# A change to a kernel

A Trainium2 kernel in Tile. Each change is traced through the code before it is run; then its result is given, and at the end why.

## The inputs

From the reference program:

~~~python
kernel_name = 'mk_seq_preln_d1_jaxref_r4_da95c1'
_drawn_inputs = setup_inputs
def setup_inputs(seed: int=0):
    np.random.seed(seed)
    _w = jnp.asarray
    def _L0_attn_setup():
        import jax, jax.numpy as jnp
        import numpy as np
        B, S, D = (4, 512, 256)
        key = jax.random.key(seed)
        k1, k2, k3, k4 = jax.random.split(key, 4)
        x = jax.random.normal(k1, (B, S, D), dtype=jnp.float32)
        Qw = jax.random.normal(k2, (D, D), dtype=jnp.float32) / 40
        Kw = jax.random.normal(k3, (D, D), dtype=jnp.float32) / 40
        Vw = jax.random.normal(k4, (D, D), dtype=jnp.float32) / 40
        return {'x': x, 'Qw': Qw, 'Kw': Kw, 'Vw': Vw}
    _L0_attn_in = _L0_attn_setup()
    def _L0_ffn_setup():
        import jax, jax.numpy as jnp
        import numpy as np
        D_IN, D_H, D_OUT = (256, 256, 256)
        D_MOE = 1024
        N_EXPERTS = 8
        TOP_K = 2
        key = jax.random.key(seed)
        ks = jax.random.split(key, 10)
        s = lambda d: 1.0 / np.sqrt(d)
        x = jax.random.normal(ks[0], (2, 512, D_IN), dtype=jnp.float32)
        W_in = jax.random.normal(ks[1], (D_IN, D_H), dtype=jnp.float32) * s(D_IN)
        b_in = jnp.zeros((D_H,), jnp.float32)
        W_gate = jax.random.normal(ks[2], (D_H, N_EXPERTS), dtype=jnp.float32) * s(D_H)
        b_gate = jnp.zeros((N_EXPERTS,), jnp.float32)
        W1 = jax.random.normal(ks[3], (N_EXPERTS, D_H, D_MOE), dtype=jnp.float32) * s(D_H)
        b1 = jnp.zeros((N_EXPERTS, D_MOE), jnp.float32)
        W2 = jax.random.normal(ks[4], (N_EXPERTS, D_MOE, D_H), dtype=jnp.float32) * s(D_MOE)
        b2 = jnp.zeros((N_EXPERTS, D_H), jnp.float32)
        W_out = jax.random.normal(ks[5], (D_H, D_OUT), dtype=jnp.float32) * s(D_H)
        b_out = jnp.zeros((D_OUT,), jnp.float32)
        return {'x': x, 'W_in': W_in, 'b_in': b_in, 'W_gate': W_gate, 'b_gate': b_gate, 'W1': W1, 'b1': b1, 'W2': W2, 'b2': b2, 'W_out': W_out, 'b_out': b_out}
    _L0_ffn_in = _L0_ffn_setup()
    _d = {'L0_attn_x': _L0_attn_in['x'], 'L0_attn_Qw': _L0_attn_in['Qw'], 'L0_attn_Kw': _L0_attn_in['Kw'], 'L0_attn_Vw': _L0_attn_in['Vw'], 'L0_ffn_W_in': _L0_ffn_in['W_in'], 'L0_ffn_b_in': _L0_ffn_in['b_in'], 'L0_ffn_W_gate': _L0_ffn_in['W_gate'], 'L0_ffn_b_gate': _L0_ffn_in['b_gate'], 'L0_ffn_W1': _L0_ffn_in['W1'], 'L0_ffn_b1': _L0_ffn_in['b1'], 'L0_ffn_W2': _L0_ffn_in['W2'], 'L0_ffn_b2': _L0_ffn_in['b2'], 'L0_ffn_W_out': _L0_ffn_in['W_out'], 'L0_ffn_b_out': _L0_ffn_in['b_out']}
    _x0 = _d['L0_attn_x']
    _d['L0_attn_x'] = jax.random.normal(jax.random.fold_in(jax.random.key(seed), 1), (1, 4096, 256), dtype=_x0.dtype)
    del _x0
    return _d
def setup_inputs(seed=0):
    import zlib
    import numpy as np
    out = dict(_drawn_inputs(seed))
    spreads = {'L0_ffn_b_in': (0.0, 0.1),
     'L0_ffn_b_gate': (0.0, 0.1),
     'L0_ffn_b1': (0.0, 0.1),
     'L0_ffn_b2': (0.0, 0.1),
     'L0_ffn_b_out': (0.0, 0.1)}
    factors = {}
    for name, (base, spread) in spreads.items():
        noise = np.random.default_rng([zlib.crc32(name.encode()), seed]).standard_normal(out[name].shape)
        drawn = base * np.exp(spread * noise) if base else spread * noise
        out[name] = jnp.asarray(drawn.astype(out[name].dtype))
    for name, factor in factors.items():
        out[name] = (out[name] * factor).astype(out[name].dtype)
    return out
~~~

## The kernel

This version passes the check below. Parts that the changes do not touch are left out, as marked.

~~~python
from contextlib import ExitStack
from functools import partial
import concourse.bass as bass
import concourse.tile as tile
from concourse import mybir
from concourse.bass import ds, ts
from concourse.masks import make_identity, make_upper_triangular
from concourse._compat import with_exitstack
F32 = mybir.dt.float32
I32 = mybir.dt.int32
AF = mybir.ActivationFunctionType
ALU = mybir.AluOpType
AX = mybir.AxisListType
SP = mybir.EngineType.SP
P = 128
EPS = 1e-5
MASKED = -1e38
TB = 512
QB = 256
NS = 24
SB = 256
SH = 128
TOPK = 2
SQ = 32
USUAL = 13
BETWEEN = 6
KT = VT = 8
@with_exitstack
def preln_attention_moe_kernel(
    ctx: ExitStack,
    tc: tile.TileContext,
# ... lines 32 to 38 left out
    b_gate: bass.AP,
    W1: bass.AP,
    b1: bass.AP,
    W2: bass.AP,
    b2: bass.AP,
    W_out: bass.AP,
    b_out: bass.AP,
    out: bass.AP,
):
    nc = tc.nc
    _, S, D = x.shape
    NE, _, FF = W1.shape
    NT = S // P
    NB = S // TB
    TPB = TB // P
    ND = D // P
    NF = FF // P
    QSCALE = 1.0 / D**0.5
    R = S + SB
    NBLK = (TOPK * S - NE * (SB - SH)) // SB
    NHALF = (TOPK * S - NE) // SH + NE - NBLK * (SB // SH)
    NONE = TOPK * S
    NFULL = -((NE * (SB - 1) - TOPK * (S - TB)) // SB)
    SU = SB // P
    xs = x.rearrange("o (b t p) d -> (o b) p t d", t=TPB, p=P)
    outs = out.rearrange("o (n p) d -> (o n) p d", p=P)
    const = ctx.enter_context(tc.tile_pool(name="const", bufs=1))
    stream = ctx.enter_context(tc.tile_pool(name="stream", bufs=1))
    dram = ctx.enter_context(tc.tile_pool(name="dram", bufs=1, space=bass.MemoryType.DRAM))
    psum = ctx.enter_context(tc.tile_pool(name="psum", bufs=1, space=bass.MemoryType.PSUM))
    def ps_mm(name):
        return psum.tile([P, TB], F32, tag="mm", name=name, bufs=4)
    def ps_tr(name):
        return psum.tile([P, TB], F32, tag="tr", name=name, bufs=2)
    def ps_o(name):
        return psum.tile([P, TB], F32, tag="o", name=name, bufs=2)
    rows = dram.tile([TOPK * (S + P), D], F32, name="rows")
    slots = dram.tile([NE * R, 1], I32, name="slots")
    bias1 = dram.tile([NE * P, NF], F32, name="bias1")
    parts = dram.tile([TOPK * S, D], F32, name="parts")
    xb = [stream.tile([P, TPB, D], F32, tag=f"x{b}", name=f"x{b}") for b in range(NB)]
    def load_square(w, name, queue=nc.sync):
        t = const.tile([P, ND, w.shape[1]], F32, tag=name, name=name)
        queue.dma_start(out=t, in_=w.rearrange("(c p) e -> p c e", p=P))
        return t
    def load_row(v, name):
        t = const.tile([P, v.shape[0]], F32, tag=name, name=name)
        nc.sync.dma_start(out=t, in_=v.partition_broadcast(P))
        return t
    kw_sb = load_square(Kw, "kw", nc.scalar)
    qw_sb = load_square(Qw, "qw", nc.scalar)
    for j in range(TPB):
        nc.sync.dma_start(out=xb[0][:, j, :], in_=xs[0][:, j, :])
    vw_sb = load_square(Vw, "vw")
    for b in range(1, NB):
        nc.sync.dma_start(out=xb[b], in_=xs[b])
    DG = D + NE
    win_sb = const.tile([P, ND, DG], F32, tag="win", name="win")
    nc.sync.dma_start(out=win_sb[:, :, :D], in_=W_in.rearrange("(c p) e -> p c e", p=P))
    wgate_sb = load_square(W_gate, "wgate")
    wout_sb = load_square(W_out, "wout")
# ... lines 100 to 102 left out
    NBR = NE * NF + ND
    brows = const.tile([NBR, P], F32, tag="brows", name="brows")
    nc.sync.dma_start(out=brows[: NE * NF, :], in_=b1.rearrange("e (f p) -> (e f) p", p=P))
    nc.sync.dma_start(out=brows[NE * NF :, :], in_=b_in.rearrange("(c p) -> c p", p=P))
    ident = const.tile([P, P], F32, tag="ident", name="ident")
    make_identity(nc, ident)
    mask = const.tile([P, P], F32, tag="mask", name="mask")
# ... lines 110 to 119 left out
    ones = const.tile([P, P], F32, tag="ones", name="ones")
    nc.gpsimd.memset(ones, 1.0)
    half = const.tile([P, NT], F32, tag="half", name="half")
    nc.gpsimd.memset(half, -0.5)
    def prepare_biases():
        ptb = ps_tr("pbias")
        nc.tensor.transpose(ptb[:, :NBR], brows, ident[:NBR, :NBR])
        biasT = const.tile([P, NBR], F32, tag="biasT", name="biasT")
        nc.vector.tensor_copy(biasT, ptb[:, :NBR])
        nc.sync.dma_start(
            out=bias1.rearrange("(e p) f -> p e f", p=P),
            in_=biasT[:, : NE * NF].rearrange("p (e f) -> p e f", f=NF),
        )
        winT = piece("winT", ND, D)
        for k in range(ND):
            pt = ps_tr(f"pwin{k}")
            for c in range(ND):
                nc.tensor.transpose(pt[:, ts(c, P)], win_sb[:, c, ts(k, P)], ident)
            nc.vector.tensor_copy(winT[:, k, :], pt[:, :D])
        for c in range(ND):
            pg = ps_o(f"pwg{c}")
            for k in range(ND):
                nc.tensor.matmul(
                    pg[:, :NE],
                    lhsT=winT[:, k, ts(c, P)],
                    rhs=wgate_sb[:, k, :],
                    start=(k == 0),
                    stop=(k == ND - 1),
                )
            nc.vector.tensor_copy(win_sb[:, c, D:], pg[:, :NE])
        binc = piece("binc", ND, P)
        nc.vector.tensor_copy(
            binc, biasT[:, NE * NF :].unsqueeze(2).to_broadcast([P, ND, P])
        )
        pg = ps_o("pbg")
        for k in range(ND):
            nc.tensor.matmul(
                pg[:, :NE],
                lhsT=binc[:, k, :],
# ... lines 159 to 161 left out
            )
        nc.vector.tensor_tensor(bgate_bc, pg[:, :NE], bgate_bc, ALU.add)
    stats = ctx.enter_context(tc.tile_pool(name="stats", bufs=4))
    lns = [
        tuple(
            const.tile([P, NT, w], F32, tag=f"ln{k}{s}", name=f"ln{k}{s}")
# ... lines 168 to 171 left out
    def ln_stats(k, t):
        st = stats.tile([P, 6], F32, tag="bn", name=f"bn{k}_{t}")
        nc.vector.bn_stats(out=st, in_=xb[t // TPB][:, t % TPB, :])
        nc.vector.bn_aggr(out=lns[k][0][:, t, :], in_=st)
    def ln_rstd(k, b):
        s = ts(b, TPB)
        mv, rstd, _ = lns[k]
        nc.gpsimd.tensor_scalar_add(rstd[:, s, 0], mv[:, s, 1], EPS)
        nc.gpsimd.tensor_tensor(rstd[:, s, 0], rstd[:, s, 0], half[:, s], ALU.pow)
    def ln_rows(k, b, pool):
# ... lines 182 to 187 left out
        for j in range(TPB):
            t = b * TPB + j
            z = pool.tile([P, D], F32, tag=f"z{k}", name=f"z{k}_{t}", bufs=TPB)
# ... lines 191 to 195 left out
    def turn(k, b, zs, zT):
        for c in range(ND):
            pt = ps_tr(f"pz{k}_{b}_{c}")
            for j in range(TPB):
                nc.tensor.transpose(pt[:, ts(j, P)], zs[j][:, ts(c, P)], ident)
            nc.vector.tensor_copy(zT[:, c, :], pt)
    share = [const.tile([P, NT], F32, tag=f"share{k}", name=f"share{k}") for k in range(TOPK)]
    seen = const.tile([P, NE], F32, tag="seen0", name="seen0")
    nc.gpsimd.memset(seen, 0.0)
    def enter(b, zs, pool):
        zT = pool.tile([P, ND, TB], F32, tag="z1T", name=f"z1T{b}", bufs=1)
        turn(1, b, zs, zT)
        hr = pool.tile([P, TPB, D], F32, tag="hr", name=f"hr{b}", bufs=1)
        lg = pool.tile([P, TPB, NE], F32, tag="lg", name=f"lg{b}", bufs=2)
        for j in range(TPB):
            ph = ps_mm(f"ph{b}_{j}")
            for c in range(ND):
                nc.tensor.matmul(
                    ph[:, :DG],
                    lhsT=zT[:, c, ts(j, P)],
                    rhs=win_sb[:, c, :],
                    start=(c == 0),
                    stop=(c == ND - 1),
                )
            nc.vector.tensor_tensor(lg[:, j, :], ph[:, D:DG], bgate_bc, ALU.add)
            nc.vector.tensor_tensor(hr[:, j, :], ph[:, :D], bin_bc, ALU.add)
        for k in range(TOPK):
            put = nc.sync.dma_start(
                out=rows[ts(b, TOPK * TB), :].rearrange("(t p k) d -> p t k d", p=P, k=TOPK)[
                    :, :, k, :
                ],
                in_=hr,
            )
            if b == NB - 1:
                tc.add_to_no_dep_group("last", put.ins)
        return lg
    def route(b, lg, seen, pool):
        def small(name, w=1):
            return pool.tile([P, TPB, w], F32, tag=name, name=f"{name}{b}", bufs=2)
        def wide(a):
            return a.to_broadcast([P, TPB, NE])
# ... lines 237 to 258 left out
        now = const.tile([P, NE], F32, tag=f"seen{b + 1}", name=f"seen{b + 1}")
# ... lines 260 to 272 left out
        for k in range(TOPK):
            nc.vector.tensor_tensor(hot[k], hot[k], place, ALU.mult)
            at, ati = small(f"at{k}"), pool.tile(
# ... lines 276 to 301 left out
    attn = ctx.enter_context(tc.tile_pool(name="attn", bufs=1))
    def piece(name, *shape):
        return attn.tile([P, *shape], F32, tag="s", name=name, bufs=NS)
    zT = [attn.tile([P, ND, TB], F32, tag="kt", name=f"zT{b}", bufs=KT) for b in range(NB)]
    vb = [attn.tile([P, TPB, D + 1], F32, tag="v", name=f"v{b}", bufs=VT) for b in range(NB)]
    qk_sb = attn.tile([P, ND, D], F32, tag="qk", name="qk")
    qT = {}
    def prepare_scores():
        wT = {}
        for name, w in (("qwT", qw_sb), ("kwT", kw_sb)):
            wT[name] = attn.tile([P, ND, D], F32, tag=name, name=name)
# ... lines 313 to 329 left out
    def stats0(b):
        for t in range(b * TPB, (b + 1) * TPB):
            ln_stats(0, t)
        ln_rstd(0, b)
    def project(b):
        qT[b] = attn.tile([P, ND, TB], F32, tag="qT", name=f"qT{b}", bufs=2)
# ... lines 336 to 359 left out
    KU = QB // P
    QPB = TB // QB
    def scores(g, between=None):
        b, q = divmod(g, QPB)
        ss, mx = [], None
        top = attn.tile([P, QB], F32, tag="top", name=f"top{g}", bufs=2)
        for c in range(g + 1):
# ... lines 367 to 383 left out
            if c < g:
# ... lines 385 to 387 left out
                else:
                    old = mx
                    mx = attn.tile([P, TB], F32, tag="mx", name=f"mx{g}_{c}", bufs=2)
# ... lines 391 to 404 left out
            for u in range(1, KU):
                nc.vector.tensor_tensor(
                    top[:, u * P :], top[:, u * P :], s[:, u, u * P :], ALU.max
                )
        pt = ps_tr(f"pt{g}")
        for u in range(KU):
            nc.tensor.transpose(pt[:, ts(u, P)], top[:, ts(u, P)], ident)
        m = attn.tile([P, KU], F32, tag="m", name=f"m{g}", bufs=2)
        nc.vector.tensor_reduce(
            m, pt[:, :QB].rearrange("p (u k) -> p u k", k=P), AX.X, ALU.max
        )
        pm = ps_tr(f"pmax{g}")
        for u in range(KU):
            nc.tensor.transpose(pm[:, ts(u, P)], m[:, u : u + 1].to_broadcast([P, P]), ident)
        for c in range(g + 1):
            s = ss[c]
            if c < g:
                nc.vector.tensor_tensor(
                    s, s, pm[:, :QB].unsqueeze(1).to_broadcast([P, KU, QB]), ALU.subtract
                )
                nc.scalar.activation(s, s, AF.Exp)
                continue
            for u in range(KU):
                nc.vector.tensor_tensor(
                    s[:, u, u * P :], s[:, u, u * P :], pm[:, u * P : QB], ALU.subtract
                )
                nc.scalar.activation(s[:, u, u * P :], s[:, u, u * P :], AF.Exp)
        return ss
    def attend(g, ss):
        po = [ps_o(f"po{g}_{u}") for u in range(KU)]
        for c in range(g + 1):
            for k in range(KU):
                kt = c * KU + k
                for u in range(k if c == g else 0, KU):
                    nc.tensor.matmul(
                        po[u][:, : D + 1],
                        lhsT=ss[c][:, k, ts(u, P)],
                        rhs=vb[kt // TPB][:, kt % TPB, :],
                        start=(kt == 0),
                        stop=(kt == g * KU + u),
                    )
        for u in range(KU):
            t = g * KU + u
            rinv = attn.tile([P, 1], F32, tag="rinv", name=f"rinv{t}", bufs=4)
            nc.vector.reciprocal(rinv, po[u][:, D : D + 1])
            xt = xb[t // TPB][:, t % TPB, :]
            nc.vector.scalar_tensor_tensor(
                xt, po[u][:, :D], rinv, xt, ALU.mult, ALU.add
            )
            ln_stats(1, t)
    def plan(k, seen, n, size, spare, taken=None):
        def row8(name, dt=F32):
            return const.tile([P, NE], dt, tag=name + k, name=name + k)
        def table(name, *w, dt=F32):
            return const.tile([P, n, *w], dt, tag=name + k, name=name + k)
        def over_blocks(a):
            return a.unsqueeze(1).to_broadcast([P, n, NE])
        pn = ps_o("pn" + k)
        nc.tensor.matmul(pn[:, :NE], lhsT=ones, rhs=seen, start=True, stop=True)
        count, need = row8("count", I32), row8("need")
        nc.vector.tensor_scalar_add(count, pn[:, :NE], float(spare))
        nc.vector.tensor_single_scalar(
            count, count, size.bit_length() - 1, ALU.arith_shift_right
        )
        nc.vector.tensor_copy(need, count)
        if taken is not None:
            nc.vector.tensor_tensor(need, need, taken, ALU.subtract)
        upto, start = row8("upto"), row8("start")
        nc.vector.tensor_tensor_scan(upto, ones[:, :NE], need, 0.0, ALU.mult, ALU.add)
        nc.vector.tensor_tensor(start, upto, need, ALU.subtract)
        now = row8("now")
        nc.vector.tensor_scalar(now, start, -1.0, float(n), ALU.mult, ALU.add)
        nc.vector.tensor_scalar_max(now, now, 0.0)
        nc.vector.tensor_tensor(now, now, need, ALU.min)
        if taken is not None:
            nc.vector.tensor_tensor(now, now, taken, ALU.add)
            nc.vector.tensor_tensor(start, start, taken, ALU.subtract)
        index = blocks[:, :n].unsqueeze(2)
        grid = table("grid", NE)
        nc.vector.tensor_tensor(
            grid, over_blocks(upto), index.to_broadcast([P, n, NE]), ALU.is_le
        )
        whose, base = table("whose", 1), table("base", 1)
        nc.vector.tensor_reduce(whose, grid, AX.X, ALU.add)
        nc.vector.tensor_scalar_min(whose, whose, float(NE - 1))
        nc.vector.tensor_tensor(
            grid, over_blocks(number), whose.to_broadcast([P, n, NE]), ALU.is_equal
        )
        nc.vector.tensor_tensor(grid, grid, over_blocks(start), ALU.mult)
        nc.vector.tensor_reduce(base, grid, AX.X, ALU.add)
        nc.vector.tensor_tensor(base, index, base, ALU.subtract)
        nc.vector.tensor_scalar(base, base, float(S // size), float(size), ALU.min, ALU.mult)
        nc.vector.scalar_tensor_tensor(base, whose, float(R), base, ALU.mult, ALU.add)
        whose_i, base_i = table("whose_i", dt=I32), table("base_i", dt=I32)
        nc.vector.tensor_copy(whose_i, whose[:, :, 0])
        nc.vector.tensor_copy(base_i, base[:, :, 0])
        total = const.tile([P, 1], I32, tag="total" + k, name="total" + k)
        nc.vector.tensor_copy(total, upto[:, NE - 1 :])
        return whose_i, base_i, now, total
    sure = "whose and base are clamped when they are computed"
    AHEAD = 3
    ALONE = AHEAD + 4
    tables = {}
    work, halves = [], 0
    for n in range(NBLK):
        if n >= ALONE and halves < (n - ALONE + 1) * USUAL // (NBLK - ALONE):
            work.append(("c", halves))
            halves += 1
        work.append(("a", n) if n < NFULL else ("b", n - NFULL))
    more = [("c", m) for m in range(USUAL, NHALF)]
    def fetch_rows(item):
        k, m = item
        su = (SH if k == "c" else SB) // P
        name = f"{k}{m}"
        at = nc.values_load(
            tables[k][1][:1, m : m + 1],
            engines=[SP],
            min_val=0,
            max_val=NE * R - su * P,
            skip_runtime_bounds_check_because=sure,
        )
        slot = const.tile([P, su], I32, tag="slot", name=f"slot_{name}", bufs=10)
        get = nc.sync.dma_start(
            out=slot, in_=slots[ds(at, su * P), :].rearrange("(p u) o -> p (u o)", u=su)
        )
        if k == "a":
            tc.declare_no_dep(get.ins, group="last", reason="full blocks' slots are others")
        h = piece(f"h_{name}", su, D)
        for u in range(su):
            get = nc.gpsimd.indirect_dma_start(
                out=h[:, u, :],
                out_offset=None,
                in_=rows,
                in_offset=bass.IndirectOffsetOnAxis(ap=slot[:, u : u + 1], axis=0),
            )
            if k == "a":
                tc.declare_no_dep(get.ins, group="last", reason="full blocks' rows are others")
        return slot, h
    used = 0
    def fetch_weights(item):
        nonlocal used
        k, m = item
        name, home = f"{k}{m}", used // 2 % 2
        used += 1
        e = nc.values_load(
            tables[k][0][:1, m : m + 1],
            engines=[SP],
            min_val=0,
            max_val=NE - 1,
            skip_runtime_bounds_check_because=sure,
        )
        home, bufs = (("kt", KT), ("v", VT))[home]
        w1, w2 = [], []
        for c in range(ND):
            w1.append(attn.tile([P, FF], F32, tag=home, name=f"w1_{name}_{c}", bufs=bufs))
            nc.sync.dma_start(
                out=w1[c], in_=W1[ds(e, 1), ts(c, P), :].rearrange("o p f -> p (o f)")
            )
        for c in range(2):
            w2.append(
                attn.tile([P, NF // 2, D], F32, tag=home, name=f"w2_{name}_{c}", bufs=bufs)
            )
            nc.sync.dma_start(
                out=w2[c],
                in_=W2[ds(e, 1), ts(c, FF // 2), :].rearrange("o (f p) d -> p (o f) d", p=P),
            )
        c1 = const.tile([P, NF], F32, tag="c1", name=f"c1_{name}", bufs=6)
        nc.sync.dma_start(out=c1, in_=bias1[ds(e * P, P), :])
        c2 = piece(f"c2_{name}", D)
        nc.sync.dma_start(out=c2, in_=b2[ds(e, 1), :].to_broadcast([P, D]))
        return w1, w2, c1, c2
    steady = False
    def pin(done):
        if steady:
            tc.keep_in_program_order(done)
    def squares(to, of):
        for f in range(P // SQ):
            for q in range(P // SQ):
                pin(
                    nc.vector.transpose(
                        to[ts(f, SQ)][..., ts(q, SQ)], of[ts(q, SQ)][..., ts(f, SQ)]
                    )
                )
    def turn_rows(item, h):
        k, m = item
        su = h.shape[1]
        hT = piece(f"hT_{k}{m}", ND, su * P)
        squares(
            hT.rearrange("p c (u s) -> p c u s", u=su),
            h.rearrange("p u (c f) -> p c u f", c=ND),
        )
        return hT
    def hidden(item, got, hT, behind=()):
        k, m = item
        _, _, w1, _, c1, _ = got
        if k == "c":
            for finish in behind:
                finish()
            return hidden_half(f"{k}{m}", w1, c1, hT)
        mid, behind = [], list(behind)
        for f in range(NF):
            if f % 2 == 0:
                mid.append(piece(f"mid_{k}{m}_{f}", 2, SB))
            pm = ps_mm(f"pm_{k}{m}_{f}")
            for c in range(ND):
                pin(
                    nc.tensor.matmul(
                        pm[:, :SB],
                        lhsT=w1[c][:, ts(f, P)],
                        rhs=hT[:, c, :],
                        start=(c == 0),
                        stop=(c == ND - 1),
                    )
                )
            pin(
                nc.scalar.activation(
                    mid[f // 2][:, f % 2, :], pm[:, :SB], AF.Relu, bias=c1[:, f : f + 1]
                )
            )
            if f > 2:
                for finish in behind[:2]:
                    finish()
                behind = behind[2:]
        return [mid[f // 2][:, f % 2, :] for f in range(NF)], ()
    def hidden_half(name, w1, c1, hT):
        raw = attn.tile([P, FF], F32, tag="z1T", name=f"raw_{name}", bufs=1)
        for i in range(FF // TB):
            pm = ps_mm(f"pm_{name}_{i}")
            for c in range(ND):
                pin(
                    nc.tensor.matmul(
                        pm,
                        lhsT=hT[:, c, :],
                        rhs=w1[c][:, ts(i, TB)],
                        start=(c == 0),
                        stop=(c == ND - 1),
                    )
                )
            pin(nc.scalar.copy(raw[:, ts(i, TB)], pm))
        mid = attn.tile([P, NF, P], F32, tag="qT", name=f"mid_{name}", bufs=2)
        squares(mid, raw.rearrange("p (b f) -> p b f", f=P))
        def finish(f):
            pin(
                nc.scalar.activation(
                    mid[:, f, :], mid[:, f, :], AF.Relu, bias=c1[:, f : f + 1]
                )
            )
        return [mid[:, f, :] for f in range(NF)], [partial(finish, f) for f in range(NF)]
    def contribute(item, got, mid):
        k, m = item
        slot, h, _, w2, _, c2 = got
        su = h.shape[1]
        y = piece(f"y_{k}{m}", su, D)
        for u in range(su):
            name = f"pe_{k}{m}_{u}"
            pe = ps_o(name) if u else ps_tr(name)
            for f in range(NF):
                pin(
                    nc.tensor.matmul(
                        pe[:, :D],
                        lhsT=mid[f][:, ts(u, P)],
                        rhs=w2[f // (NF // 2)][:, f % (NF // 2), :],
                        start=(f == 0),
                        stop=(f == NF - 1),
                    )
                )
            pin(nc.vector.tensor_tensor(y[:, u, :], pe[:, :D], c2, ALU.add))
            put = nc.gpsimd.indirect_dma_start(
                out=parts,
                out_offset=bass.IndirectOffsetOnAxis(ap=slot[:, u : u + 1], axis=0),
                in_=y[:, u, :],
                in_offset=None,
                bounds_check=NONE - 1,
                oob_is_err=False,
            )
            tc.declare_no_dep(put.ins, group="parts", reason="assignments are distinct")
            tc.add_to_no_dep_group("parts", put.ins)
    stats0(0)
    ready = prepare_scores()
    first_rows = ln_rows(0, 0, attn)
    with tc.issue_after(ready.ins):
        turn(0, 0, first_rows, zT[0])
    ready = project(0)
    with tc.issue_after(ready.ins):
        stats0(1)
    before = const.tile([P, P], F32, tag="before", name="before")
    make_upper_triangular(nc, before, 1.0, diag=False)
    rank = const.tile([P, TPB, NE], F32, tag="rank", name="rank")
    first = const.tile([P, TPB, NE], F32, tag="first", name="first")
    number = const.tile([P, NE], F32, tag="number", name="number")
    for e in range(NE):
        nc.gpsimd.memset(rank[:, :, e : e + 1], float(NE - e))
        nc.gpsimd.memset(first[:, :, e : e + 1], float(e * R))
        nc.gpsimd.memset(number[:, e : e + 1], float(e))
    blocks = const.tile([P, NFULL], F32, tag="blocks", name="blocks")
    nc.gpsimd.iota(
        blocks, [[1, NFULL]], base=0, channel_multiplier=0, allow_small_or_imprecise_dtypes=True
    )
    assign = const.tile([P, NT, TOPK], I32, tag="assign", name="assign")
    nc.gpsimd.iota(assign, [[TOPK * P, NT], [1, TOPK]], base=0, channel_multiplier=TOPK)
    empty = attn.tile([P, NE * R // P], I32, tag="s", name="empty", bufs=NS)
    nc.gpsimd.memset(empty, NONE)
    nc.sync.dma_start(out=slots.rearrange("(p n) o -> p (n o)", p=P), in_=empty)
    zero = piece("zero", D)
    nc.gpsimd.memset(zero, 0.0)
    nc.sync.dma_start(
        out=rows[TOPK * (S - TB) :, :].rearrange("(t p) d -> p t d", p=P),
        in_=zero.unsqueeze(1).to_broadcast([P, TOPK * (TPB + 1), D]),
    )
    prepare_biases()
    row = scores(0)
    for g in range(NT // KU):
        b, q = divmod(g, QPB)
        coming = q == 0 and b + 1 < NB
        lg = []
        def send():
            lg.append(enter(b - 1, rows1, attn))
        last = q == 0 and b == NB - 1
        nxt = None
        if g + 1 < NT // KU:
            nxt = scores(g + 1, send if last else None)
        if coming:
            ahead = ln_rows(0, b + 1, attn)
        if last:
            seen = route(b - 1, lg[0], seen, attn)
            tables["a"] = plan("a", seen, NFULL, SB, 0)
            got, hTs = {}, {}
            for n in range(AHEAD + 1):
                got[n] = fetch_rows(work[n])
            for n in range(AHEAD):
                got[n] += fetch_weights(work[n])
        elif q == 0 and b > 0:
            send()
        if coming:
            turn(0, b + 1, ahead, zT[b + 1])
        attend(g, row)
        row = nxt
        if coming:
            project(b + 1)
        if lg and not last:
            seen = route(b - 1, lg[0], seen, attn)
        if q == QPB - 1:
            ln_rstd(1, b)
            if b + 2 < NB:
                stats0(b + 2)
            rows1 = ln_rows(1, b, attn)
    for n in range(AHEAD):
        hTs[n] = turn_rows(work[n], got[n][1])
    mid, behind = hidden(work[0], got[0], hTs.pop(0))
    for n, item in enumerate(work):
        steady = n >= AHEAD
        if n + AHEAD + 1 < len(work):
            got[n + AHEAD + 1] = fetch_rows(work[n + AHEAD + 1])
        if n + AHEAD < len(work):
            got[n + AHEAD] += fetch_weights(work[n + AHEAD])
        following = None
        if n + 1 < len(work):
            following, behind = hidden(work[n + 1], got[n + 1], hTs.pop(n + 1), behind)
        if n == 0:
            lg = enter(NB - 1, rows1, attn)
        if n == 1:
            seen = route(NB - 1, lg, seen, attn)
            tables["b"] = plan("b", seen, NBLK - NFULL, SB, SB - SH - 1, tables["a"][2])
            taken = const.tile([P, NE], F32, tag="halves", name="halves")
            nc.vector.tensor_scalar_mul(taken, tables["b"][2], float(SB // SH))
            tables["c"] = plan("c", seen, NHALF, SH, SH - 1, taken)
            halves_left = nc.values_load(
                tables["c"][3][:1, :1],
                min_val=0,
                max_val=NHALF,
                skip_runtime_bounds_check_because="the sum of the experts' half blocks",
            )
        contribute(item, got.pop(n), mid)
        if n + AHEAD < len(work):
            hTs[n + AHEAD] = turn_rows(work[n + AHEAD], got[n + AHEAD][1])
        mid = following
    steady = False
    with tc.If(halves_left > USUAL):
        for item in more:
            one = fetch_rows(item) + fetch_weights(item)
            mid, behind = hidden(item, one, turn_rows(item, one[1]))
            for finish in behind:
                finish()
            contribute(item, one, mid)
    HT = TPB // 2
    yps = {}
    for b in range(NB):
        for i in range(2):
            home, bufs = (("kt", KT), ("v", VT))[i]
            yp = attn.tile([P, HT, TOPK, D], F32, tag=home, name=f"yp{b}_{i}", bufs=bufs)
            part = parts[ds((b * TPB + i * HT) * P * TOPK, HT * P * TOPK), :].rearrange(
                "(t p k) d -> p t k d", p=P, k=TOPK
            )
            step = 1 if b == 0 else HT
            for j in range(0, HT, step):
                nc.sync.dma_start(out=yp[:, j : j + step], in_=part[:, j : j + step])
            yps[b, i] = yp
    def gather(b):
        pts = [ps_tr(f"pa{b}_{c}") for c in range(ND)]
        for i in range(2):
            acc = piece(f"acc{b}_{i}", HT, D)
            yp = yps[b, i]
            for j in range(HT):
                t = b * TPB + i * HT + j
                nc.scalar.mul(acc[:, j, :], yp[:, j, 0, :], share[0][:, t : t + 1])
                nc.vector.scalar_tensor_tensor(
# ... lines 811 to 814 left out
                    ALU.mult,
                    ALU.add,
                )
                for c in range(ND):
                    nc.tensor.transpose(
                        pts[c][:, ts(i * HT + j, P)], acc[:, j, ts(c, P)], ident
                    )
        aT = [piece(f"aT{b}_{c}", TB) for c in range(ND)]
        for c in range(ND):
            nc.scalar.copy(aT[c], pts[c])
        return aT
    def leave(b, aT):
        for i in range(2):
            ot = piece(f"ot{b}_{i}", HT, D)
            for j in range(HT):
                pf = ps_mm(f"pf{b}_{i}_{j}")
                for c in range(ND):
                    nc.tensor.matmul(
                        pf[:, :D],
                        lhsT=aT[c][:, ts(i * HT + j, P)],
                        rhs=wout_sb[:, c, :],
                        start=(c == 0),
                        stop=(c == ND - 1),
                    )
                t = i * HT + j
                nc.vector.tensor_tensor(ot[:, j, :], pf[:, :D], xb[b][:, t, :], ALU.add)
                if b == NB - 1:
                    nc.sync.dma_start(out=outs[b * TPB + t], in_=ot[:, j, :])
            if b < NB - 1:
                t = b * TPB + i * HT
                nc.sync.dma_start(out=outs[t : t + HT].rearrange("t p d -> p t d"), in_=ot)
    aT = gather(0)
    for b in range(NB):
        following = gather(b + 1) if b + 1 < NB else None
        leave(b, aT)
        aT = following
_INS = [
# ... lines 852 to 855 left out
_OUTS = [((1, 4096, 256), "float32")]
def kernel(**inputs):
# ... lines 858 to 864 left out
    for name in _INS:
        a = _np.ascontiguousarray(inputs[name])
        arrays[f"in_{name}_dram"] = a
        args.append(nc.dram_tensor(f"in_{name}_dram", a.shape, _mybir.dt.from_np(a.dtype), kind="ExternalInput").ap())
    for i, (shape, dtype) in enumerate(_OUTS):
        dt = _mybir.dt.from_np(_np.dtype(dtype))
        args.append(nc.dram_tensor(f"out_{i}_dram", shape, dt, kind="ExternalOutput").ap())
    with _tile.TileContext(nc) as tc:
        preln_attention_moe_kernel(tc, *args)
    r = _run(nc, [arrays], core_ids=[0])
    got = tuple(r.results[0][f"out_{i}_dram"] for i in range(len(_OUTS)))
    return got[0]
~~~

## The check

Each version is built for the chip and then run in the instruction-level simulator with its race detector on. The run must end, and the outputs must be finite and agree with the reference within bounds. A version can fail by a data race, a semaphore race, a deadlock, NaN or inf, wrong values, a read of memory that it has not written, or a refusal by the build. The simulator fills memory that was never written with NaN and refuses most reads of bytes that still belong to an earlier tile. Tile gives a tile its slot at its first write; tiles of one tag take their slots in the order in which the code first writes them, while other ready work may be reordered; a deadlock over slots is found when the kernel is built. The race detector takes semaphore waits and drains, with what follows from them, as order. Queue order serves between TensorE's matmuls and transposes, except in the row-tile case below; on another engine it does not order a compute instruction's write after an earlier compute instruction's read, whatever the distance. It also counts as data races, when nothing orders them, two engines on one PSUM bank and 32-partition quadrant, reads included; two matmuls from different row tiles of one tiling mode into one bank and quadrant; and two Pool instructions in which different Q7 cores both read or both write the same 16 partitions, the cores being counted from each operand's start partition. A wait on an engine's compute instruction covers its earlier compute instructions. Most reads of SBUF or PSUM bytes last written under another tensor's name are refused, padding included.

## Change 1, to the kernel above

~~~diff
--- before.py
+++ after.py
@@ -20,9 +20,10 @@
 NS = 24
 SB = 256
 SH = 128
+SQR = 64
 TOPK = 2
 SQ = 32
-USUAL = 13
+USUAL = 6
 BETWEEN = 6
 KT = VT = 8
 @with_exitstack
@@ -55,8 +56,9 @@
     NF = FF // P
     QSCALE = 1.0 / D**0.5
     R = S + SB
-    NBLK = (TOPK * S - NE * (SB - SH)) // SB
-    NHALF = (TOPK * S - NE) // SH + NE - NBLK * (SB // SH)
+    NBLK = (TOPK * S - NE * (SB - SQR)) // SB
+    NHALF = (TOPK * S - NE * (SH - SQR)) // SH - NBLK * (SB // SH)
+    NPAIR = ((TOPK * S - NE) // SQR + NE - (NBLK * SB + NHALF * SH) // SQR + 1) // 2
     NONE = TOPK * S
     NFULL = -((NE * (SB - 1) - TOPK * (S - TB)) // SB)
     SU = SB // P
@@ -505,30 +507,37 @@
     AHEAD = 3
     ALONE = AHEAD + 4
     tables = {}
-    work, halves = [], 0
+    small = [("c", m) for m in range(NHALF)] + [("d", m) for m in range(USUAL)]
+    work, done = [], 0
     for n in range(NBLK):
-        if n >= ALONE and halves < (n - ALONE + 1) * USUAL // (NBLK - ALONE):
-            work.append(("c", halves))
-            halves += 1
+        if n >= ALONE and done < (n - ALONE + 1) * len(small) // (NBLK - ALONE):
+            work.append(small[done])
+            done += 1
         work.append(("a", n) if n < NFULL else ("b", n - NFULL))
-    more = [("c", m) for m in range(USUAL, NHALF)]
+    more = [("d", m) for m in range(USUAL, NPAIR)]
     def fetch_rows(item):
         k, m = item
-        su = (SH if k == "c" else SB) // P
+        su = (SB if k in "ab" else SH) // P
         name = f"{k}{m}"
-        at = nc.values_load(
-            tables[k][1][:1, m : m + 1],
-            engines=[SP],
-            min_val=0,
-            max_val=NE * R - su * P,
-            skip_runtime_bounds_check_because=sure,
-        )
         slot = const.tile([P, su], I32, tag="slot", name=f"slot_{name}", bufs=10)
-        get = nc.sync.dma_start(
-            out=slot, in_=slots[ds(at, su * P), :].rearrange("(p u) o -> p (u o)", u=su)
-        )
-        if k == "a":
-            tc.declare_no_dep(get.ins, group="last", reason="full blocks' slots are others")
+        parties = 2 if k == "d" else 1
+        rest = P // parties
+        for j in range(parties):
+            at = nc.values_load(
+                tables[k][1][:1, parties * m + j : parties * m + j + 1],
+                engines=[SP],
+                min_val=0,
+                max_val=NE * R - su * rest,
+                skip_runtime_bounds_check_because=sure,
+            )
+            get = nc.sync.dma_start(
+                out=slot[ts(j, rest), :],
+                in_=slots[ds(at, su * rest), :].rearrange("(p u) o -> p (u o)", u=su),
+            )
+            if k == "a":
+                tc.declare_no_dep(
+                    get.ins, group="last", reason="full blocks' slots are others"
+                )
         h = piece(f"h_{name}", su, D)
         for u in range(su):
             get = nc.gpsimd.indirect_dma_start(
@@ -544,35 +553,41 @@
     def fetch_weights(item):
         nonlocal used
         k, m = item
-        name, home = f"{k}{m}", used // 2 % 2
-        used += 1
-        e = nc.values_load(
-            tables[k][0][:1, m : m + 1],
-            engines=[SP],
-            min_val=0,
-            max_val=NE - 1,
-            skip_runtime_bounds_check_because=sure,
-        )
-        home, bufs = (("kt", KT), ("v", VT))[home]
-        w1, w2 = [], []
-        for c in range(ND):
-            w1.append(attn.tile([P, FF], F32, tag=home, name=f"w1_{name}_{c}", bufs=bufs))
+        parties = 2 if k == "d" else 1
+        sets, c2 = [], attn.tile([P, D], F32, tag="z0", name=f"c2_{k}{m}", bufs=TPB)
+        for j in range(parties):
+            name, home = f"{k}{m}_{j}", used // 2 % 2
+            used += 1
+            e = nc.values_load(
+                tables[k][0][:1, parties * m + j : parties * m + j + 1],
+                engines=[SP],
+                min_val=0,
+                max_val=NE - 1,
+                skip_runtime_bounds_check_because=sure,
+            )
+            home, bufs = (("kt", KT), ("v", VT))[home]
+            w1, w2 = [], []
+            for c in range(ND):
+                w1.append(attn.tile([P, FF], F32, tag=home, name=f"w1_{name}_{c}", bufs=bufs))
+                nc.sync.dma_start(
+                    out=w1[c], in_=W1[ds(e, 1), ts(c, P), :].rearrange("o p f -> p (o f)")
+                )
+            for c in range(2):
+                w2.append(
+                    attn.tile([P, NF // 2, D], F32, tag=home, name=f"w2_{name}_{c}", bufs=bufs)
+                )
+                nc.sync.dma_start(
+                    out=w2[c],
+                    in_=W2[ds(e, 1), ts(c, FF // 2), :].rearrange("o (f p) d -> p (o f) d", p=P),
+                )
+            c1 = const.tile([P, NF], F32, tag="c1", name=f"c1_{name}", bufs=7)
+            nc.sync.dma_start(out=c1, in_=bias1[ds(e * P, P), :])
+            rest = P // parties
             nc.sync.dma_start(
-                out=w1[c], in_=W1[ds(e, 1), ts(c, P), :].rearrange("o p f -> p (o f)")
-            )
-        for c in range(2):
-            w2.append(
-                attn.tile([P, NF // 2, D], F32, tag=home, name=f"w2_{name}_{c}", bufs=bufs)
-            )
-            nc.sync.dma_start(
-                out=w2[c],
-                in_=W2[ds(e, 1), ts(c, FF // 2), :].rearrange("o (f p) d -> p (o f) d", p=P),
-            )
-        c1 = const.tile([P, NF], F32, tag="c1", name=f"c1_{name}", bufs=6)
-        nc.sync.dma_start(out=c1, in_=bias1[ds(e * P, P), :])
-        c2 = piece(f"c2_{name}", D)
-        nc.sync.dma_start(out=c2, in_=b2[ds(e, 1), :].to_broadcast([P, D]))
-        return w1, w2, c1, c2
+                out=c2[ts(j, rest), :], in_=b2[ds(e, 1), :].to_broadcast([rest, D])
+            )
+            sets.append((w1, w2, c1))
+        return sets, c2
     steady = False
     def pin(done):
         if steady:
@@ -596,11 +611,12 @@
         return hT
     def hidden(item, got, hT, behind=()):
         k, m = item
-        _, _, w1, _, c1, _ = got
-        if k == "c":
+        _, _, sets, _ = got
+        if k in "cd":
             for finish in behind:
                 finish()
-            return hidden_half(f"{k}{m}", w1, c1, hT)
+            return hidden_half(f"{k}{m}", sets, hT)
+        w1, _, c1 = sets[0]
         mid, behind = [], list(behind)
         for f in range(NF):
             if f % 2 == 0:
@@ -626,48 +642,55 @@
                     finish()
                 behind = behind[2:]
         return [mid[f // 2][:, f % 2, :] for f in range(NF)], ()
-    def hidden_half(name, w1, c1, hT):
+    def hidden_half(name, sets, hT):
+        rest = P // len(sets)
         raw = attn.tile([P, FF], F32, tag="z1T", name=f"raw_{name}", bufs=1)
         for i in range(FF // TB):
             pm = ps_mm(f"pm_{name}_{i}")
             for c in range(ND):
-                pin(
-                    nc.tensor.matmul(
-                        pm,
-                        lhsT=hT[:, c, :],
-                        rhs=w1[c][:, ts(i, TB)],
-                        start=(c == 0),
-                        stop=(c == ND - 1),
+                for j, (w1, _, _) in enumerate(sets):
+                    pin(
+                        nc.tensor.matmul(
+                            pm[ts(j, rest), :],
+                            lhsT=hT[:, c, ts(j, rest)],
+                            rhs=w1[c][:, ts(i, TB)],
+                            start=(c == 0),
+                            stop=(c == ND - 1),
+                        )
                     )
-                )
             pin(nc.scalar.copy(raw[:, ts(i, TB)], pm))
         mid = attn.tile([P, NF, P], F32, tag="qT", name=f"mid_{name}", bufs=2)
         squares(mid, raw.rearrange("p (b f) -> p b f", f=P))
+        for j, (_, _, c1) in enumerate(sets[1:], 1):
+            for f in range(NF):
+                on = mid[:, f, ts(j, rest)]
+                pin(
+                    nc.vector.tensor_scalar(on, on, c1[:, f : f + 1], 0.0, ALU.add, ALU.max)
+                )
         def finish(f):
-            pin(
-                nc.scalar.activation(
-                    mid[:, f, :], mid[:, f, :], AF.Relu, bias=c1[:, f : f + 1]
-                )
-            )
+            on = mid[:, f, :rest]
+            pin(nc.scalar.activation(on, on, AF.Relu, bias=sets[0][2][:, f : f + 1]))
         return [mid[:, f, :] for f in range(NF)], [partial(finish, f) for f in range(NF)]
     def contribute(item, got, mid):
         k, m = item
-        slot, h, _, w2, _, c2 = got
+        slot, h, sets, c2 = got
         su = h.shape[1]
+        rest = P // len(sets)
         y = piece(f"y_{k}{m}", su, D)
         for u in range(su):
             name = f"pe_{k}{m}_{u}"
             pe = ps_o(name) if u else ps_tr(name)
             for f in range(NF):
-                pin(
-                    nc.tensor.matmul(
-                        pe[:, :D],
-                        lhsT=mid[f][:, ts(u, P)],
-                        rhs=w2[f // (NF // 2)][:, f % (NF // 2), :],
-                        start=(f == 0),
-                        stop=(f == NF - 1),
+                for j, (_, w2, _) in enumerate(sets):
+                    pin(
+                        nc.tensor.matmul(
+                            pe[ts(j, rest), :D],
+                            lhsT=mid[f][:, ts(u, P)][:, ts(j, rest)],
+                            rhs=w2[f // (NF // 2)][:, f % (NF // 2), :],
+                            start=(f == 0),
+                            stop=(f == NF - 1),
+                        )
                     )
-                )
             pin(nc.vector.tensor_tensor(y[:, u, :], pe[:, :D], c2, ALU.add))
             put = nc.gpsimd.indirect_dma_start(
                 out=parts,
@@ -764,22 +787,25 @@
             lg = enter(NB - 1, rows1, attn)
         if n == 1:
             seen = route(NB - 1, lg, seen, attn)
-            tables["b"] = plan("b", seen, NBLK - NFULL, SB, SB - SH - 1, tables["a"][2])
-            taken = const.tile([P, NE], F32, tag="halves", name="halves")
-            nc.vector.tensor_scalar_mul(taken, tables["b"][2], float(SB // SH))
-            tables["c"] = plan("c", seen, NHALF, SH, SH - 1, taken)
-            halves_left = nc.values_load(
-                tables["c"][3][:1, :1],
+            tables["b"] = plan("b", seen, NBLK - NFULL, SB, SQR - 1, tables["a"][2])
+            def twice(k):
+                taken = const.tile([P, NE], F32, tag="twice" + k, name="twice" + k)
+                nc.vector.tensor_scalar_mul(taken, tables[k][2], 2.0)
+                return taken
+            tables["c"] = plan("c", seen, NHALF, SH, SQR - 1, twice("b"))
+            tables["d"] = plan("d", seen, 2 * NPAIR, SQR, SQR - 1, twice("c"))
+            quarters_left = nc.values_load(
+                tables["d"][3][:1, :1],
                 min_val=0,
-                max_val=NHALF,
-                skip_runtime_bounds_check_because="the sum of the experts' half blocks",
+                max_val=2 * NPAIR,
+                skip_runtime_bounds_check_because="the sum of the experts' quarters",
             )
         contribute(item, got.pop(n), mid)
         if n + AHEAD < len(work):
             hTs[n + AHEAD] = turn_rows(work[n + AHEAD], got[n + AHEAD][1])
         mid = following
     steady = False
-    with tc.If(halves_left > USUAL):
+    with tc.If(quarters_left > 2 * USUAL):
         for item in more:
             one = fetch_rows(item) + fetch_weights(item)
             mid, behind = hidden(item, one, turn_rows(item, one[1]))
~~~

### Trace

1. Hunks, with S=4096, D=256, NE=8, FF=1024.
- Constants: `SQR = 64`, `USUAL = 6`.
- Counts: `NBLK` = 6656//256 = 26; `NHALF` = 60−52 = 8; `NPAIR` = (127+8−120+1)//2 = 8; `NFULL` stays 21.
- `work` interleaves 8 "c" and 6 "d" items; `more` = d6, d7.
- `fetch_rows`: a "d" item fills `slot` (tag "slot") with two 64-partition DMAs.
- `fetch_weights`: "d" loads two sets into tags "kt"/"v"; `c1` gets 7 bufs; `c2` moves from tag "s" to "z0".
- `hidden`, `hidden_half`: two matmul groups per "mm" bank on partition halves; a new VectorE `tensor_scalar` on `mid`.
- `contribute`: two groups in `pe` (tag "tr").
- Plans b, c, d, `twice`, `quarters_left`, the `If` bound 12.

2. Does `work` place every small item? For n=7..25, `(n-6)*14//19` runs 0,1,2,2,3,4,5,5,6,7,8,8,9,10,11,11,12,13,14. It never rises by more than one, so all 14 are placed, each followed by a block. Tail: a18, d0, a19, d1, a20, d2, b0, b1, d3, b2, d4, b3, d5, b4. The first small item, c0, is index 8, fetched at trip 4, after the tables are traced at `n == 1`. The last item, b4, runs d5's eight `finish` calls at f=3..6, two each, ahead of `contribute(d5)`.

3. Does `blocks[:, :n]` fit? `blocks` has 21 columns; n is 21, 5, 8, 16. In range.

4. Do the plans cover every assignment once? Let cnt be an expert's count; the sum is 8192.
- b: (cnt+63)>>8 sums to at least (8192+504−2040)/256 = 26, so 21+5 entries are all real; `need` ≥ 0 since "a" took floors of earlier counts.
- c: (cnt+63)>>7 ≥ 2·((cnt+63)>>8) ≥ `twice("b")`; the sum is at least (8696−1016)/128 = 60, less 52 gives 8.
- d: (cnt+63)>>6 is the ceiling in quarters, at least `twice("c")`. The sum lies between 128 and 135; less 120 leaves 8..15, inside the 16 entries and `max_val=16`.
Entries 0..11 run in d0..d5; 12..15 run under `quarters_left > 12`. `now` includes `taken`, so doubling it converts blocks to halves and halves to quarters, and `base` = (index − start)·64 begins where the halves end.

5. Surplus quarters? With index ≥ total, `whose` clamps to 7 and index − start ≥ need + taken, past expert 7's count. `base` ≤ 7R + 4096; 64 entries end at 7R+4160 < 8R = 7R+4352. Those entries hold `NONE` from the `empty` DMA; the gather reads row 8192, zeroed by the `zero` DMA (rows 7168..8447), and `bounds_check=NONE - 1` drops the scatter. No row of `parts` is written twice or missed.

6. Who writes the split tiles? `slot[ts(j, rest), :]` for j=0,1 covers partitions 0–63 and 64–127 before the gather reads `slot[:, 0:1]`. `c2[ts(j, rest), :]` likewise covers all 128 before `tensor_tensor(y, pe, c2)`. For a, b, c `rest` = 128, one full write. Table columns are 2m+j ≤ 15.

7. Does `c2` fit tag "z0"? The printed line in `ln_rows` gives `[P, D]`, `bufs=TPB`, and the calls pass `attn`: same pool, shape and count. The last z0 rows (block 7) are written at g=12 and read by `turn` there; the first `c2` comes at g=14. At trip n, `c2` of n..n+3 are live, four in four slots, and n+3 takes the slot freed by `contribute(n-1)`.

8. Do interleaved groups clear each other's bits? In `hidden_half`: c=0, j=0 start on partitions 0–63; c=0, j=1 start on 64–127; then c=1 accumulates on each. The Trainium skill, "PSUM — Partial Sum Buffer", states that a start clears the bank only over the quadrants written and that groups in different quadrants of one bank are independent. j=0 owns quadrants 0–1, j=1 owns 2–3, so both sums survive; `pe` behaves alike over f=0..7. The same source allows column tiles to share a bank and forbids it for row tiles; both operands here start at partition 0 with K=128, one row tile. Both halves are written before `scalar.copy` and `tensor_tensor` read the whole tile.

9. Are the 64-column matmuls legal? `lhsT` is [128, 64], `rhs` [128, 512] or [128, 256], output at partition 0 or 64, one bank. The Trainium skill, "TensorE: Matmul & The Clock Gate", puts the column tile at the output's start partition, among 0/32/64/96. It notes elsewhere a forced column mask for float32r; these operands are F32. On a refusal of plain fp32 column tiles the Trainium skill does not say, so a small doubt stays here.

10. Right weights on right tokens? `hT[:, c, ts(j, rest)]` holds tokens of quarter j, giving `raw` partitions of quarter j. After `squares`, `mid[:, f, :]` has features on partitions and tokens on columns. Columns 64–127 get `c1` of set 1 with add then max 0.0 on VectorE, in place on exactly the same bytes, SBUF only, with an fp32 pointer scalar at partition 0. Its VectorE neighbours are the transposes that write `mid`, a tracked read-after-write. Columns 0–63 get set 0's bias on ScalarE in `finish`. The ranges are disjoint, and both precede the `contribute` matmuls that read them.

11. Do weight slots deadlock? "kt" and "v" hold two sets each, in the order kt, kt, v, v, so set t needs set t−4 released. The prefetch window a18, d0, a19, d1 is six sets against four. d1's second set, traced at trip a18, needs d0's first set, freed by `contribute(d0)` one trip later.
What does that `contribute` need? `hidden(a19)` first, hence sets of d0 and a19 together: three consecutive sets, at most two per tag, which fit once a17's and a18's are released by earlier trips.

12. One more link: at trip d0, `h` of a20's successor d2... corrected: `fetch_rows(work[n+4])` with n = d0 fetches d2's predecessor chain a19, d1, a20, d2, so it is d2. Its `h` (tag "s") must be first written before a19's `mid` pieces. That gather needs the `slot` DMAs on SP, traced after d1's stalled weight DMAs. These depend only on table d, `slots` and a free "slot" buffer (10 bufs, about five live), under another tag, so they are ready work that may pass the stalled loads. `pin` wraps only TensorE, ScalarE and VectorE instructions, never these DMAs. The cycle does not close, given that reordering. Removing `c2` from "s" also lowers that tag's load.

13. Smaller places. `c1`: at most six sets in a window, seven bufs. Inside the `If`, `used` = 46: d6 takes v, v and d7 kt, kt, eight tiles each, in sequence. Space grows by under 1 KiB of tables while b and c tables shrink; the total cannot be formed, since allocations lie in left-out lines. `small` and `done` are shadowed locally in `route` and `pin`. No waits were removed; the "last" exemption still applies to "a" only. The bodies of `route` and `ln_rows` are partly left out and unchanged.

14. Weighing. No printed line leads to a certain fault. The riskiest new access is the pair of groups in one bank, closed by `pm[ts(j, rest), :]` and `pe[ts(j, rest), :D]` lying in separate quadrants. The remaining risks, in order: a slot deadlock at build should the `slot` DMAs be held behind stalled weight loads (step 12), then a refusal of the fp32 column tile or of space. The forecast is a pass.

Verdict before the run: it passes the check (chance of passing: 67 in 100).

### Result

The version deadlocked.

~~~text
DeadlockException: Deadlock detected!
Tile w2_d1_1_0_7182 (needed by I-7183, InstDMACopy from kernel.py::579) is waiting for a slot of tag 'v' of pool 'attn' (bufs=8); all of that tag's slots are held by w1_d1_0_0_7164, w1_d1_0_1_7166, w1_d1_1_0_7178, w1_d1_1_1_7180, w2_d0_0_0_6944, w2_d0_0_1_6946, w2_d1_0_0_7168, w2_d1_0_1_7170.
Tile pm_a19_4_7320 (needed by I-7321, InstMatmult from kernel.py::627) is waiting for a slot of tag 'mm' of pool 'psum' (bufs=4); all of that tag's slots are held by pm_a19_0_7300, pm_a19_1_7304, pm_a19_2_7309, pm_a19_3_7313.
If the tiles on a line above must be live at the same time, raise bufs= for their tag or give some of them another tag.
  line 898, in kernel: with _tile.TileContext(nc) as tc:
~~~

## Trying a fix

Tag `v` line: `w2_d1_1_0` needs a slot; besides d1's six tiles only `w2_d0_0_0` and `w2_d0_0_1` hold any. `contribute(d0)` frees those, and it is traced after `hidden(a19)`. Tag `mm` line: `pm_a19_4` waits for `pm_a19_0..3`, which leave through activations into `mid_a19_0`, tag `s`. That tile is first written after `h_d2`, whose `slot` loads use SP behind d1's stalled load. They are likely held there, so step 12's reordering is the error. The two-set loop in `fetch_weights` sets this off: the window of `AHEAD + 1` items a18, d0, a19, d1 is six sets, while `kt` and `v` hold (8+8)//4 = 4. Prefetch must be limited to sets that `contribute` calls traced earlier have released. Later d windows slip alike; one bound in the loop mends all, without 32 KiB of extra slots.

~~~diff
--- before.py
+++ after.py
@@ -775,10 +775,14 @@
         hTs[n] = turn_rows(work[n], got[n][1])
     mid, behind = hidden(work[0], got[0], hTs.pop(0))
+    due, room = AHEAD, (KT + VT) // (ND + 2)
+    def sets_in(items):
+        return sum(2 if k == "d" else 1 for k, _ in items)
     for n, item in enumerate(work):
         steady = n >= AHEAD
         if n + AHEAD + 1 < len(work):
             got[n + AHEAD + 1] = fetch_rows(work[n + AHEAD + 1])
-        if n + AHEAD < len(work):
-            got[n + AHEAD] += fetch_weights(work[n + AHEAD])
+        while due < min(n + AHEAD + 1, len(work)) and sets_in(work[n : due + 1]) <= room:
+            got[due] += fetch_weights(work[due])
+            due += 1
         following = None
         if n + 1 < len(work):
~~~

At most four consecutive sets are now live, two per tag, so every weight load waits only for a `contribute` traced before it. Item n+1 is always loaded by trip n, since two items need at most four sets; d1 moves to trip a19. Single-set windows are unchanged, and `z0` and `c1` still suffice. What remains is what the deadlock hid: the fp32 column tiles, or a race in the split tiles. A pass is likely. Chance of passing: 77 in 100.

The patched version passed the check.

The run confirms that limiting live sets to four removes the deadlock; it does not test the SP link, a guess. Only `pm_a19_0` and `pm_a19_1` leave into `mid_a19_0`; `pm_a19_2` and `pm_a19_3` leave into `mid_a19_2`. The patched version was not run on a chip. "every weight load waits only for a `contribute` traced before it" is false: a2's load waits for `vb` tiles that `attend(15)`, traced later, still reads. The patch cures the fault for the check and gives up prefetch overlap: d1 is loaded two trips later.

## Why change 1 failed

A prefetch distance counted in items bounds slots only while the fullest window of items takes no more of them than `bufs`. In the original kernel every item was one set, so `AHEAD + 1` items were exactly the four sets of "kt" and "v", and from the fifth set on each load took slots freed by an earlier-traced `hidden` or `contribute`. Counting sets instead of items restores that order.

On a chip. The build stops while the instructions are being ordered, so no program exists and nothing reaches a chip.

The trace in hindsight. Step 11 had the numbers: "six sets against four", with d1's second set waiting on `contribute(d0)` one trip later. Step 12 followed the likely chain through `h` of d2 and then dismissed it: the `slot` DMAs "are ready work that may pass the stalled loads" and "The cycle does not close, given that reordering." It took a reordering that is only permitted as one that is certain, and never asked whether `values_load` with `engines=[SP]` and the DMAs addressed by `ds(at, ...)` can pass a stalled load on SP. No printed line grants that.

The dependence on later-traced work could be read from the code before the run. Step 14 named this deadlock first among its remaining risks, yet its "No printed line leads to a certain fault" and its chance of 67 ranked it too low. The fp32 column tiles and the space, its next risks, passed the check in the patched version. The counts of steps 1, 2 and 4 recount correctly.

To carry over. When a change lets one pipeline item take more tiles of a tag while the prefetch distance stays in items, count tiles per tag in the fullest window against `bufs`. If a load then waits for a slot freed only by later-traced work that depends on later DMAs from the same queue, do not count on reordering to rescue the build from a deadlock.
